# A change to a kernel

A Trainium2 kernel in raw Bass. Each change is traced through the code before it is run; then its result is given, and at the end why.

## The inputs

The reference program's inputs, by name, type and shape:

~~~text
x: float32 [2, 256, 512]
ctx_4096: float32 [2, 512, 512]
L0_xattn_x1_scale: float32 [1]
L0_xattn_x1_zp: float32 [1]
L0_xattn_x2_scale: float32 [1]
L0_xattn_x2_zp: float32 [1]
L0_ffn_c1_w: float32 [16, 512]
L0_ffn_c2_w: float32 [1792, 16]
L0_ffn_w1: float32 [1792, 512]
L0_ffn_w2t: float32 [1792, 512]
L1_xattn_Wq: float32 [512, 4096]
L1_xattn_bq: float32 [4096]
L1_xattn_Wkv: float32 [512, 2048]
L1_xattn_bkv: float32 [2048]
L1_xattn_Wo: float32 [4096, 512]
L1_xattn_bo: float32 [512]
L1_ffn_route_w: float32 [8, 512]
L1_ffn_A: float32 [8, 16, 512]
L1_ffn_Bw: float32 [8, 512, 16]
~~~

## The kernel

This version passes the check below. Parts that the changes do not touch are left out, as marked.

~~~python
from contextlib import ExitStack
import concourse.bass as bass
from concourse import mybir
ALU = mybir.AluOpType
ACT = mybir.ActivationFunctionType
AX_X = mybir.AxisListType.X
F32 = mybir.dt.float32
F32R = mybir.dt.float32r
BF16 = mybir.dt.bfloat16
P = 128
BATCH, SEQ, DIM, CTX = 2, 256, 512, 512
TOK = BATCH * SEQ
TT = TOK // P
KD = DIM // P
MT = CTX // P
INTER, BLK, RANK = 1792, 32, 16
CHUNK = 256
NCHUNK = INTER // CHUNK
CI = CHUNK // P
NHEAD, NKV, HDIM = 32, 8, 128
G = NHEAD // NKV
EXP, ER = 8, 128
EPS = 1e-5
QMAX = 255.0
CENTRE = 128.0
ROUND = 1.5 * 2.0 ** 23
SCALE = 1.0 / HDIM ** 0.5
RING = 5
UNITS = 16
def xattn_ffn_kernel(nc: bass.Bass, x_in, ctx_in, s1_in, z1_in, s2_in, z2_in, c1_in, c2_in, w1_in, w2_in,
                     wq_in, bq_in, wkv_in, bkv_in, wo_in, bo_in, route_in, a_in, bw_in, out):
    with ExitStack() as ctx:
        def sbuf(stack, name, shape, dt):
            return stack.enter_context(nc.sbuf_tensor(name, shape, dt))
        def pair(stack, name, shape):
            return (sbuf(stack, name + "_hi", shape, F32R), sbuf(stack, name + "_lo", shape, F32R))
        def sem(name):
            return ctx.enter_context(nc.semaphore(name))
        x = sbuf(ctx, "x", [P, TT, DIM], F32)
        ctxT = pair(ctx, "ctxT", [P, KD, BATCH * CTX])
        xT = pair(ctx, "xT", [P, KD, TOK])
# ... lines 42 to 48 left out
        bias_v = sbuf(ctx, "bias_v", [P, 1], F32)
# ... lines 50 to 61 left out
        neg_max = sbuf(ctx, "neg_max", [P, UNITS], F32)
        neg_bias = sbuf(ctx, "neg_bias", [P, UNITS], F32)
        exp_sum = sbuf(ctx, "exp_sum", [P, UNITS], F32)
        exp_inv = sbuf(ctx, "exp_inv", [P, UNITS], F32)
        w_raw = sbuf(ctx, "w_raw", [P, RING, 512], F32)
        wk = pair(ctx, "wk", [P, KD, HDIM])
        wv = pair(ctx, "wv", [P, KD, HDIM])
# ... lines 69 to 118 left out
        wo = pair(ctx, "wo", [P, G, DIM])
        prob = sbuf(ctx, "prob", [P, 4, CTX], F32)
        probT = [pair(ctx, f"probT{i}", [P, MT, 512]) for i in range(2)]
        o = pair(ctx, "o", [P, G, TOK])
        bank = [ctx.enter_context(nc.psum_tensor(f"bank{i}", [P, 512], F32)) for i in range(8)]
# ... lines 124 to 126 left out
        ld_w = [sem(f"ld_ring{s}") for s in range(RING)]
# ... lines 128 to 147 left out
        w_hi, w_lo = sem("w_hi"), sem("w_lo")
        proj_made, proj_hi, proj_read = sem("proj_made"), sem("proj_hi"), sem("proj_read")
        bias_set, bv_set = sem("bias_set"), sem("bv_set")
        s_made, max_made, exp_made, inv_made, prob_made = (
            sem(n) for n in ("s_made", "max_made", "exp_made", "inv_made", "prob_made"))
        nb_made = sem("nb_made")
        pT_made, pT_hi, pT_lo = sem("pT_made"), sem("pT_hi"), sem("pT_lo")
        o_made, o_hi, o_lo = sem("o_made"), sem("o_hi"), sem("o_lo")
        wo_made, wo_added = sem("wo_made"), sem("wo_added")
# ... lines 157 to 161 left out
        wq_cols = wq_in.rearrange("(k p) n -> k p n", p=P)
        wkv_cols = wkv_in.rearrange("(k p) n -> p k n", p=P)
        wo_rows = wo_in.rearrange("(g j p) d -> g j p d", j=G, p=P)
        def mm3(dst, left, right, start, stop, sl=None, sr=None):
            nc.tensor.matmul(dst, left(0), right(0), start=start, stop=False)
            nc.tensor.matmul(dst, left(0), right(1), start=False, stop=False)
            return nc.tensor.matmul(dst, left(1), right(0), start=False, stop=stop)
        block = ctx.enter_context(nc.Block())
        @block.sync
        def _(sp):
            for i, src in enumerate((s1_in, s2_in, z1_in, z2_in)):
                sp.dma_start(scal[:, i:i + 1], src.rearrange("(a n) -> a n", a=1).to_broadcast([P, 1])).then_inc(ld_scal, 16)
            sp.dma_start(x[:, :, :], x_rows).then_inc(ld_x, 16)
            for b in range(BATCH):
                sp.dma_start(ctx_raw[:, b * MT:(b + 1) * MT, :], ctx_rows[b]).then_inc(ld_ctx[b], 16)
            sp.dma_start(c2_raw[:, :, :], c2_in.rearrange("(i p) r -> p i r", p=P)).then_inc(ld_c2, 16)
            sp.wait_ge(pool_const, 1)
# ... lines 179 to 185 left out
            def weight(n, src, slot, shaped=False):
                if not isinstance(n, int) or n >= RING:
                    sp.wait_ge(w_lo, n - RING + 1)
                dst = w_raw[:, slot, :]
                if shaped:
                    dst = dst.rearrange("p (k n) -> p k n", k=KD)
                sp.dma_start(dst, src).then_inc(ld_w[slot], 16)
            def projection_weights(n0, s0, g):
                weight(n0, wkv_cols[:, :, bass.ts(g, HDIM)], s0 % RING, True)
                weight(n0 + 1, wkv_cols[:, :, bass.ds(g * HDIM + NKV * HDIM, HDIM)], (s0 + 1) % RING, True)
                for kk in range(KD):
                    weight(n0 + 2 + kk, wq_cols[kk, :, bass.ts(g, G * HDIM)], (s0 + 2 + kk) % RING)
            projection_weights(0, 0, 0)
            with sp.Fori(1, NCHUNK) as c:
# ... lines 200 to 202 left out
                sp.dma_start(w2_raw[:, :, :], w2_rows[c]).then_inc(ld_w2, 16)
            def out_weights(n0, s0, g):
                for j in range(G):
                    weight(n0 + j, wo_rows[g, j], (s0 + j) % RING)
            with sp.Fori(0, NKV - 1) as g:
                out_weights(6 + 10 * g, 6, g)
                projection_weights(10 + 10 * g, 10, g + 1)
            out_weights(6 + 10 * (NKV - 1), 6, NKV - 1)
            sp.wait_ge(proj_made, 10 * NKV)
            sp.dma_start(a_raw[:, :], a_in.rearrange("e r d -> (e r) d")).then_inc(ld_last, 16)
            sp.dma_start(r_raw[:, :], route_in).then_inc(ld_last, 16)
# ... lines 214 to 221 left out
        def _(pool):
# ... lines 223 to 228 left out
            nc.gpsimd.iota(desc[:, :, :], pattern=[[0, 16], [-1, BLK]], base=BLK, channel_multiplier=0,
                           allow_small_or_imprecise_dtypes=True).then_inc(pool_const, 1)
            nc.gpsimd.iota(desc8[:, :, :], pattern=[[0, TT], [-1, EXP]], base=EXP, channel_multiplier=0,
                           allow_small_or_imprecise_dtypes=True).then_inc(pool_const, 1)
            pool.wait_ge(pool_const, 3)
            nc.gpsimd.tensor_copy(ident_b[:, :], ident[:, :]).then_inc(pool_const, 1)
            def low_half(n, slot_count, slot, dst_hi, dst_lo, shaped=False):
                pool.wait_ge(w_hi, n + 1)
                src = w_raw[:, slot, :]
                if shaped:
                    src = src.rearrange("p (k n) -> p k n", k=KD)
                nc.gpsimd.tensor_tensor(dst_lo, src, dst_hi, ALU.subtract).then_inc(w_lo, 1)
            def projection_low(n0, s0):
                low_half(n0, None, s0 % RING, wk[0][:, :, :], wk[1][:, :, :], True)
                low_half(n0 + 1, None, (s0 + 1) % RING, wv[0][:, :, :], wv[1][:, :, :], True)
                for kk in range(KD):
                    low_half(n0 + 2 + kk, None, (s0 + 2 + kk) % RING, wq[0][:, kk, :], wq[1][:, kk, :])
            projection_low(0, 0)
            with pool.Fori(0, NCHUNK) as c:
                pool.wait_ge(w2_hi, c + 1)
                nc.gpsimd.tensor_tensor(w2[1][:, :, :], w2_raw[:, :, :], w2[0][:, :, :], ALU.subtract).then_inc(w2_lo, 1)
            def normalise(g, u):
                pool.wait_ge(inv_made, UNITS * g + u + 1)
                nc.gpsimd.tensor_tensor(prob[:, u % 4, :], prob[:, u % 4, :], exp_inv[:, u:u + 1].to_broadcast([P, CTX]),
                                        ALU.mult).then_inc(prob_made, 1)
            def group(g, last):
                n0 = 6 + 10 * g
                for u in range(UNITS):
                    normalise(g, u)
                    if 2 <= u < 6:
                        j = u - 2
                        low_half(n0 + j, None, (6 + j) % RING, wo[0][:, j, :], wo[1][:, j, :])
                    if last:
                        continue
                    if u == 6:
                        low_half(n0 + 4, None, 10 % RING, wk[0][:, :, :], wk[1][:, :, :], True)
                    if u == 7:
                        low_half(n0 + 5, None, 11 % RING, wv[0][:, :, :], wv[1][:, :, :], True)
                    if 8 <= u < 12:
                        kk = u - 8
                        low_half(n0 + 6 + kk, None, (12 + kk) % RING, wq[0][:, kk, :], wq[1][:, kk, :])
            with pool.Fori(0, NKV - 1) as g:
                group(g, False)
            group(NKV - 1, True)
        @block.tensor
        def _(pe):
# ... lines 275 to 322 left out
            def x_transposed(n):
                for kk in range(KD):
                    if kk >= 2:
                        pe.wait_ge(xT_lo, KD * n + kk - 1)
                    for t in range(TT):
                        if kk == 0:
                            pe.wait_ge(xn_made, TT * (n + 1) + t + 1)
                        ins = nc.tensor.transpose(bank[kk % 2][:, t * P:(t + 1) * P], xn[:, t, kk * P:(kk + 1) * P],
                                                  ident[:, :])
                    ins.then_inc(xT_made, 1)
# ... lines 333 to 339 left out
            def transpose_w1(c):
                pe.wait_ge(ld_w1, 16 * (c + 1))
                for part in range(2):
                    if not isinstance(c, int) or c >= 1:
                        pe.wait_ge(h_masked, 4 * c - 1 + part)
                    for kk in range(2):
                        for i in range(CI):
                            ins = nc.tensor.transpose(bank[1 + part][:, kk * CHUNK + i * P:kk * CHUNK + (i + 1) * P],
                                                      w1_raw[:, i, (2 * part + kk) * P:(2 * part + kk + 1) * P], ident[:, :])
                    ins.then_inc(w1T_made, 1)
            def inter(c, half):
                if half == 1:
                    pe.wait_ge(oh_step, 10 * c + 5)
                elif not isinstance(c, int) or c >= 1:
                    pe.wait_ge(oh_step, 10 * c)
                for t in range(2 * half, 2 * half + 2):
                    ins = nc.tensor.matmul(bank[0][:, (t % 2) * CHUNK:(t % 2 + 1) * CHUNK], t_stack[:, t * P:(t + 1) * P],
                                           c2_stack[:, bass.ts(c, CHUNK)], start=True, stop=True)
                ins.then_inc(inter_made, 1)
            def transpose_h(c, t):
                pe.wait_ge(h_masked, 4 * c + t + 1)
                if t >= 1:
                    pe.wait_ge(hT_lo, 4 * c + t)
                for i in range(CI):
                    ins = nc.tensor.transpose(bank[3][:, i * P:(i + 1) * P], h[:, t % 2, i * P:(i + 1) * P], ident[:, :])
                ins.then_inc(hT_made, 1)
            def down(c, t, first, last):
                pe.wait_ge(hT_lo, 4 * c + t + 1)
                for i in range(CI):
                    ins = mm3(bank[4 + t][:, :], lambda s: hT[s][:, i, t * P:(t + 1) * P], lambda s: w2[s][:, i, :],
                              first and i == 0, last and i == CI - 1)
                ins.then_inc(y_made, 1)
            def chunk(c, first, last):
                pe.wait_ge(w1T_lo, 2 * (c + 1))
                for t in range(TT):
                    if t >= 2:
                        pe.wait_ge(h_masked, 4 * c + t - 1)
                    for kk in range(KD):
                        ins = mm3(bank[1 + t % 2][:, 0:CHUNK], lambda s: xT[s][:, kk, t * P:(t + 1) * P],
                                  lambda s: w1T[s][:, kk, :], kk == 0, kk == KD - 1)
                    ins.then_inc(h_made, 1)
                    if t >= 1:
                        transpose_h(c, t - 1)
                if not last:
                    transpose_w1(c + 1)
                    inter(c + 1, 0)
                pe.wait_ge(w2_lo, c + 1)
                down(c, 0, first, last)
                transpose_h(c, 3)
                down(c, 1, first, last)
                if not last:
                    inter(c + 1, 1)
                down(c, 2, first, last)
                down(c, 3, first, last)
# ... lines 394 to 399 left out
            with pe.Fori(1, NCHUNK - 1) as c:
                chunk(c, False, False)
            chunk(NCHUNK - 1, False, True)
            def project(idx, base, wo_base, out_ap, left, right, first_set):
                if idx >= 2:
                    pe.wait_ge(proj_read, base + idx - 1)
                else:
                    pe.wait_ge(wo_added, wo_base + 3 + idx)
                for kk in range(KD):
                    ins = mm3(out_ap, lambda s: left(s, kk), lambda s: right(s, kk), kk == 0, kk == KD - 1)
                ins.then_inc(proj_made, 1)
            def project_k(b, base, wb):
                project(b, base, wb, bank[6 + b][:, :], lambda s, kk: wk[s][:, kk, :],
                        lambda s, kk: ctxT[s][:, kk, b * CTX:(b + 1) * CTX], False)
            def project_vT(b, base, wb):
                project(2 + b, base, wb, bank[6 + b][:, :], lambda s, kk: wv[s][:, kk, :],
                        lambda s, kk: ctxT[s][:, kk, b * CTX:(b + 1) * CTX], False)
            def project_q(head, base, wb):
                idx = 4 if head == 0 else 6 + head
                project(idx, base, wb, bank[6 + idx % 2][:, :], lambda s, kk: wq[s][:, kk, head * HDIM:(head + 1) * HDIM],
                        lambda s, kk: xT[s][:, kk, :], False)
            def transpose_v(b, base):
                pe.wait_ge(proj_read, base + 4 + b)
                for m in range(MT):
                    ins = nc.tensor.transpose(bank[6 + (5 + b) % 2][:, m * P:(m + 1) * P],
                                              vT[:, b * CTX + m * P:b * CTX + (m + 1) * P], ident[:, :])
                ins.then_inc(proj_made, 1)
            def weights_ready(n):
                pe.wait_ge(w_lo, n)
            weights_ready(2)
            project_k(0, 0, 1)
            project_k(1, 0, 0)
            project_vT(0, 0, 0)
            project_vT(1, 0, 0)
            x_transposed(1)
            weights_ready(6)
            pe.wait_ge(xT_lo, 2 * KD)
            project_q(0, 0, 0)
            transpose_v(0, 0)
            transpose_v(1, 0)
            for head in range(1, G):
                project_q(head, 0, 0)
            def scores(g, u):
                quad, j = u // 4, u % 4
                b, head, lt = quad // 2, 2 * (quad % 2) + j // 2, j % 2
                if lt == 0 and b == 0:
                    pe.wait_ge(proj_read, 10 * g + (5 if head == 0 else 7 + head))
                if u >= 2:
                    pe.wait_ge(exp_made, UNITS * g + u - 1)
                at = b * SEQ + lt * P
                mm3(bank[u % 2][:, :], lambda s: q[s][:, head, at:at + P], lambda s: k[s][:, b * CTX:(b + 1) * CTX],
                    True, True).then_inc(s_made, 1)
            def transpose_p(g, u):
                pe.wait_ge(prob_made, UNITS * g + u + 1)
                if u >= 2:
                    pe.wait_ge(pT_lo, UNITS * g + u - 1)
                for m in range(MT):
                    ins = nc.tensor.transpose(bank[2 + u % 2][:, m * P:(m + 1) * P], prob[:, u % 4, m * P:(m + 1) * P],
                                              ident[:, :])
                ins.then_inc(pT_made, 1)
            def values(g, quad):
                b = quad // 2
                pe.wait_ge(pT_lo, UNITS * g + 4 * quad + 4)
                if quad >= 1:
                    pe.wait_ge(o_lo, 4 * g + quad)
                for m in range(MT):
                    ins = mm3(bank[4][:, :], lambda s: v[s][:, b * MT + m, :], lambda s: probT[quad % 2][s][:, m, :],
                              m == 0, m == MT - 1)
                ins.then_inc(o_made, 1)
            def output(g, t, last):
                pe.wait_ge(o_lo, 4 * g + 4)
                if t < 2:
                    pe.wait_ge(proj_read, 10 * NKV if last else 10 * g + 19 + t)
                else:
                    pe.wait_ge(wo_added, 4 * g + 4 + t - 1)
                for j in range(G):
                    ins = mm3(bank[6 + t % 2][:, :], lambda s: o[s][:, j, t * P:(t + 1) * P], lambda s: wo[s][:, j, :],
                              j == 0, j == G - 1)
                ins.then_inc(wo_made, 1)
            def group(g, last):
                base, wb = 10 * g + 10, 4 * g
                for u in range(UNITS):
                    scores(g, u)
                    if u >= 3:
                        transpose_p(g, u - 3)
                    if u >= 7 and u % 4 == 3:
                        values(g, (u - 7) // 4)
                transpose_p(g, 13)
                if not last:
                    weights_ready(16 + 10 * g)
                    project_k(0, base, wb)
                transpose_p(g, 14)
                transpose_p(g, 15)
                if not last:
                    project_k(1, base, wb)
                values(g, 3)
                if not last:
                    project_vT(0, base, wb)
                    project_vT(1, base, wb)
                    project_q(0, base, wb)
                    transpose_v(0, base)
                    transpose_v(1, base)
                    for head in range(1, G):
                        project_q(head, base, wb)
                else:
                    weights_ready(10 + 10 * g)
                for t in range(TT):
                    output(g, t, last)
            with pe.Fori(0, NKV - 1) as g:
# ... lines 509 to 546 left out
        def _(act):
            def root(n):
                act.wait_ge(var_made, n + 1)
                nc.scalar.activation(ln_b[:, :], ln_a[:, :], ACT.Sqrt).then_inc(sqrt_made, 1)
            root(0)
            act.wait_ge(c1T_made, 1)
            nc.scalar.copy(c1T[0][:, :, :].rearrange("p k n -> p (k n)"), bank[2][:, :]).then_inc(c1T_hi, 1)
            for b4 in range(4):
                at, n = 512 * b4, min(512, INTER - 512 * b4)
                act.wait_ge(c2_made, b4 + 1)
                nc.scalar.copy(c2_stack[:, at:at + n], bank[3 + b4][:, 0:n]).then_inc(c2_hi, 1)
            act.wait_ge(bias_made, 1)
            nc.scalar.copy(bias_all[:, :], bank[7][:, 0:48]).then_inc(bias_read, 1)
            for t in range(TT):
                act.wait_ge(xq_made, t + 1)
                nc.scalar.copy(xqT[:, :, t * P:(t + 1) * P],
                               bank[t % 2][:, 0:256].bitcast(BF16).rearrange("p (k n) -> p k n", k=KD)).then_inc(xqT_read, 1)
            root(1)
            for n in range(2 * KD):
                act.wait_ge(ctxT_made, n + 1)
                b, kk = n // KD, n % KD
                nc.scalar.copy(ctxT[0][:, kk, b * CTX:(b + 1) * CTX], bank[n % 2][:, :]).then_inc(ctxT_hi, 1)
            def x_high(n):
                for kk in range(KD):
                    act.wait_ge(xT_made, KD * n + kk + 1)
                    nc.scalar.copy(xT[0][:, kk, :], bank[kk % 2][:, :]).then_inc(xT_hi, 1)
            x_high(0)
            act.wait_ge(t_made, 1)
            nc.scalar.copy(t_stack[:, :], bank[2][:, :]).then_inc(t_hi, 1)
            def w1_high(c):
                for part in range(2):
                    act.wait_ge(w1T_made, 2 * c + part + 1)
                    nc.scalar.copy(w1T[0][:, 2 * part:2 * part + 2, :],
                                   bank[1 + part][:, :].rearrange("p (k n) -> p k n", k=2)).then_inc(w1T_hi, 1)
            def h_high(c, t):
                act.wait_ge(hT_made, 4 * c + t + 1)
                nc.scalar.copy(hT[0][:, :, t * P:(t + 1) * P],
                               bank[3][:, 0:CHUNK].rearrange("p (i n) -> p i n", i=CI)).then_inc(hT_hi, 1)
            def chunk(c, last):
                for t in range(TT - 1):
                    h_high(c, t)
                if not last:
                    w1_high(c + 1)
                h_high(c, TT - 1)
# ... lines 591 to 594 left out
            def k_high(s, b):
                if b == 0:
                    act.wait_ge(bias_set, 2 * s + 2)
                act.wait_ge(proj_made, 10 * s + b + 1)
                nc.scalar.activation(k[0][:, b * CTX:(b + 1) * CTX], bank[6 + b][:, :], ACT.Identity,
                                     bias=bias_k[:, 0:1]).then_inc(proj_hi, 1)
            def q_high(s, head):
                idx = 4 if head == 0 else 6 + head
                act.wait_ge(proj_made, 10 * s + idx + 1)
                nc.scalar.activation(q[0][:, head, :], bank[6 + idx % 2][:, :], ACT.Identity,
                                     bias=bias_q[:, head:head + 1]).then_inc(proj_hi, 1)
            def v_high(s, b):
                act.wait_ge(proj_made, 10 * s + 6 + b)
                nc.scalar.copy(v[0][:, b * MT:(b + 1) * MT, :],
                               bank[6 + (5 + b) % 2][:, :].rearrange("p (m d) -> p m d", m=MT)).then_inc(proj_hi, 1)
            k_high(0, 0)
            k_high(0, 1)
# ... lines 612 to 617 left out
                q_high(0, head)
            def exponentials(g, u):
                act.wait_ge(max_made, UNITS * g + u + 1)
                nc.scalar.activation(prob[:, u % 4, :], bank[u % 2][:, :], ACT.Exp, bias=neg_bias[:, u:u + 1],
                                     scale=SCALE, accum_out=exp_sum[:, u:u + 1]).then_inc(exp_made, 1)
            def p_high(g, u):
                quad, j = u // 4, u % 4
                if quad >= 2 and j == 0:
                    act.wait_ge(o_made, 4 * g + quad - 1)
                act.wait_ge(pT_made, UNITS * g + u + 1)
                nc.scalar.copy(probT[quad % 2][0][:, :, j * P:(j + 1) * P],
                               bank[2 + u % 2][:, :].rearrange("p (m n) -> p m n", m=MT)).then_inc(pT_hi, 1)
            def o_high(g, quad):
                b, hp = quad // 2, quad % 2
                if quad == 0:
                    act.wait_ge(bv_set, g + 1)
                act.wait_ge(o_made, 4 * g + quad + 1)
                nc.scalar.activation(o[0][:, 2 * hp:2 * hp + 2, b * SEQ:(b + 1) * SEQ],
                                     bank[4][:, :].rearrange("p (h n) -> p h n", h=2), ACT.Identity,
                                     bias=bias_v[:, 0:1]).then_inc(o_hi, 1)
            def group(g, last):
                for u in range(UNITS):
                    if u >= 3:
                        p_high(g, u - 3)
                    exponentials(g, u)
                    if u in (9, 13):
                        o_high(g, (u - 9) // 4)
                p_high(g, 13)
                o_high(g, 2)
                if not last:
                    k_high(g + 1, 0)
                p_high(g, 14)
                p_high(g, 15)
                if not last:
                    k_high(g + 1, 1)
                o_high(g, 3)
                if not last:
                    q_high(g + 1, 0)
                    v_high(g + 1, 0)
                    v_high(g + 1, 1)
                    for head in range(1, G):
                        q_high(g + 1, head)
# ... lines 660 to 676 left out
        def _(dve):
            steps = [0]
            def link(ins):
                steps[0] += 1
                ins.then_inc(dve_step, 1)
                dve.wait_ge(dve_step, steps[0])
            def note(ins):
                steps[0] += 1
                ins.then_inc(dve_step, 1)
            def noted():
                dve.wait_ge(dve_step, steps[0])
# ... lines 688 to 718 left out
            def quantise(work, to, scale, zero):
                link(nc.vector.tensor_scalar(work, work, scale, zero, ALU.mult, ALU.add))
                link(nc.vector.tensor_scalar(work, work, 0.0, QMAX, ALU.max, ALU.min))
                return nc.vector.tensor_scalar(to, work, ROUND, ROUND + CENTRE, ALU.add, ALU.subtract)
# ... lines 723 to 767 left out
            for n in range(2 * KD):
                b, kk = n // KD, n % KD
                dve.wait_ge(ctxT_hi, n + 1)
                nc.vector.tensor_tensor(ctxT[1][:, kk, b * CTX:(b + 1) * CTX], bank[n % 2][:, :],
                                        ctxT[0][:, kk, b * CTX:(b + 1) * CTX], ALU.subtract).then_inc(ctxT_lo, 1)
            def x_low(n):
                for kk in range(KD):
                    dve.wait_ge(xT_hi, KD * n + kk + 1)
                    nc.vector.tensor_tensor(xT[1][:, kk, :], bank[kk % 2][:, :], xT[0][:, kk, :], ALU.subtract)\
                        .then_inc(xT_lo, 1)
            x_low(0)
            def weight_high(n, slot_turn, slot, dst, shaped=False):
                dve.wait_ge(ld_w[slot], 16 * slot_turn)
                src = w_raw[:, slot, :]
                if shaped:
                    src = src.rearrange("p (k n) -> p k n", k=KD)
                nc.vector.tensor_copy(dst, src).then_inc(w_hi, 1)
            weight_high(0, 1, 0, wk[0][:, :, :], True)
            weight_high(1, 1, 1, wv[0][:, :, :], True)
            for kk in range(3):
                weight_high(2 + kk, 1, 2 + kk, wq[0][:, kk, :])
            dve.wait_ge(t_hi, 1)
            nc.vector.scalar_tensor_tensor(t_stack[:, :], t_stack[:, :], neg_lo_t[:, 0:1], bank[2][:, :],
                                           ALU.mult, ALU.add).then_inc(t_lo, 1)
            def w1_low(c):
                for part in range(2):
                    dve.wait_ge(w1T_hi, 2 * c + part + 1)
                    nc.vector.tensor_tensor(w1T[1][:, 2 * part:2 * part + 2, :],
                                            bank[1 + part][:, :].rearrange("p (k n) -> p k n", k=2),
                                            w1T[0][:, 2 * part:2 * part + 2, :], ALU.subtract).then_inc(w1T_lo, 1)
            def first_maxima(c, half):
                s0 = 10 * c + 5 * half
                scores = bank[0][:, :].rearrange("p (n j) -> p n j", j=BLK)
                dve.wait_ge(inter_made, 2 * c + half + 1)
                nc.vector.tensor_reduce(oh_max[:, :], scores, AX_X, ALU.max).then_inc(oh_step, 1)
                dve.wait_ge(oh_step, s0 + 1)
                nc.vector.tensor_tensor(oh_eq[:, :, :], scores, oh_max[:, :].unsqueeze(2).to_broadcast([P, 16, BLK]),
                                        ALU.is_equal).then_inc(oh_step, 1)
                dve.wait_ge(oh_step, s0 + 2)
                nc.vector.tensor_tensor(oh_key[:, :, :], oh_eq[:, :, :], desc[:, :, :], ALU.mult).then_inc(oh_step, 1)
                dve.wait_ge(oh_step, s0 + 3)
                nc.vector.tensor_reduce(oh_first[:, :], oh_key[:, :, :], AX_X, ALU.max).then_inc(oh_step, 1)
                dve.wait_ge(oh_step, s0 + 4)
                nc.vector.tensor_tensor(one_hot[:, 2 * half:2 * half + 2, :].rearrange("p t (n j) -> p (t n) j", j=BLK),
                                        oh_key[:, :, :], oh_first[:, :].unsqueeze(2).to_broadcast([P, 16, BLK]),
                                        ALU.is_equal).then_inc(oh_step, 1)
            def mask(c, t):
                dve.wait_ge(h_made, 4 * c + t + 1)
                if t >= 2:
                    dve.wait_ge(hT_made, 4 * c + t - 1)
                nc.vector.scalar_tensor_tensor(h[:, t % 2, :], bank[1 + t % 2][:, 0:CHUNK], 0.0, one_hot[:, t, :],
                                               ALU.max, ALU.mult).then_inc(h_masked, 1)
            def h_low(c, t):
                dve.wait_ge(hT_hi, 4 * c + t + 1)
                nc.vector.tensor_tensor(hT[1][:, :, t * P:(t + 1) * P],
                                        bank[3][:, 0:CHUNK].rearrange("p (i n) -> p i n", i=CI),
                                        hT[0][:, :, t * P:(t + 1) * P], ALU.subtract).then_inc(hT_lo, 1)
            def chunk(c, first, last):
                dve.wait_ge(oh_step, 10 * c + 10)
                mask(c, 0)
                if not first:
                    dve.wait_ge(y_made, 4 * c)
                dve.wait_ge(ld_w2, 16 * (c + 1))
                nc.vector.tensor_copy(w2[0][:, :, :], w2_raw[:, :, :]).then_inc(w2_hi, 1)
                mask(c, 1)
                h_low(c, 0)
                mask(c, 2)
                h_low(c, 1)
                mask(c, 3)
                h_low(c, 2)
                if not last:
                    w1_low(c + 1)
                    first_maxima(c + 1, 0)
                h_low(c, 3)
                if not last:
                    first_maxima(c + 1, 1)
            w1_low(0)
            first_maxima(0, 0)
            first_maxima(0, 1)
            weight_high(5, 2, 0, wq[0][:, 3, :])
            chunk(0, True, False)
            with dve.Fori(1, NCHUNK - 1) as c:
                chunk(c, False, False)
            chunk(NCHUNK - 1, False, True)
            for t in range(TT):
                dve.wait_ge(y_made, 4 * (NCHUNK - 1) + t + 1)
                nc.vector.tensor_tensor(x[:, t, :], bank[4 + t][:, :], x[:, t, :], ALU.add).then_inc(wo_added, 1)
            def set_biases(s):
                nc.vector.tensor_copy(bias_q[:, :], bias_all[:, bass.ds(G * s, G)]).then_inc(bias_set, 1)
                nc.vector.tensor_copy(bias_k[:, :], bias_all[:, bass.ds(NHEAD + s, 1)]).then_inc(bias_set, 1)
            def k_low(s, b):
                if b == 0:
                    dve.wait_ge(bias_set, 2 * s + 2)
                dve.wait_ge(proj_hi, 8 * s + b + 1)
                nc.vector.scalar_tensor_tensor(k[1][:, b * CTX:(b + 1) * CTX], bank[6 + b][:, :], bias_k[:, 0:1],
                                               k[0][:, b * CTX:(b + 1) * CTX], ALU.add, ALU.subtract).then_inc(proj_read, 1)
            def vT_copy(s, b):
                dve.wait_ge(proj_made, 10 * s + 3 + b)
                nc.vector.tensor_copy(vT[:, b * CTX:(b + 1) * CTX], bank[6 + b][:, :]).then_inc(proj_read, 1)
            def q_low(s, head):
                idx = 4 if head == 0 else 6 + head
                dve.wait_ge(proj_hi, 8 * s + (3 if head == 0 else 5 + head))
                nc.vector.scalar_tensor_tensor(q[1][:, head, :], bank[6 + idx % 2][:, :], bias_q[:, head:head + 1],
                                               q[0][:, head, :], ALU.add, ALU.subtract).then_inc(proj_read, 1)
            def v_low(s, b):
                dve.wait_ge(proj_hi, 8 * s + 4 + b)
                nc.vector.tensor_tensor(v[1][:, b * MT:(b + 1) * MT, :],
                                        bank[6 + (5 + b) % 2][:, :].rearrange("p (m d) -> p m d", m=MT),
                                        v[0][:, b * MT:(b + 1) * MT, :], ALU.subtract).then_inc(proj_read, 1)
# ... lines 877 to 893 left out
                q_low(0, head)
            def row_max(g, u):
                dve.wait_ge(s_made, UNITS * g + u + 1)
                nc.vector.tensor_reduce(neg_max[:, u:u + 1], bank[u % 2][:, :], AX_X, ALU.max, negate=True).then_inc(nb_made, 1)
                dve.wait_ge(nb_made, UNITS * g + u + 1)
                nc.vector.tensor_scalar(neg_bias[:, u:u + 1], neg_max[:, u:u + 1], SCALE, None, ALU.mult).then_inc(max_made, 1)
            def inverse(g, u):
                dve.wait_ge(exp_made, UNITS * g + u + 1)
                nc.vector.reciprocal(exp_inv[:, u:u + 1], exp_sum[:, u:u + 1]).then_inc(inv_made, 1)
            def p_low(g, u):
                quad, j = u // 4, u % 4
                dve.wait_ge(pT_hi, UNITS * g + u + 1)
                nc.vector.tensor_tensor(probT[quad % 2][1][:, :, j * P:(j + 1) * P],
                                        bank[2 + u % 2][:, :].rearrange("p (m n) -> p m n", m=MT),
                                        probT[quad % 2][0][:, :, j * P:(j + 1) * P], ALU.subtract).then_inc(pT_lo, 1)
            def o_low(g, quad):
                b, hp = quad // 2, quad % 2
                if quad == 0:
                    dve.wait_ge(bv_set, g + 1)
                dve.wait_ge(o_hi, 4 * g + quad + 1)
                at = (slice(None), slice(2 * hp, 2 * hp + 2), slice(b * SEQ, (b + 1) * SEQ))
                nc.vector.scalar_tensor_tensor(o[1][at], bank[4][:, :].rearrange("p (h n) -> p h n", h=2), bias_v[:, 0:1],
                                               o[0][at], ALU.add, ALU.subtract).then_inc(o_lo, 1)
            def group(g, last):
                nc.vector.tensor_copy(bias_v[:, :], bias_all[:, bass.ds(NHEAD + NKV + g, 1)]).then_inc(bv_set, 1)
                n0 = 6 + 10 * g
                for u in range(UNITS):
                    row_max(g, u)
                    if u >= 1:
                        inverse(g, u - 1)
                    if u >= 3:
                        p_low(g, u - 3)
                    if u in (9, 13):
                        o_low(g, (u - 9) // 4)
                    i = u - 1
                    if 0 <= i < (4 if last else 10):
                        dst = (wo[0][:, i, :] if i < 4 else wk[0][:, :, :] if i == 4 else wv[0][:, :, :] if i == 5
                               else wq[0][:, i - 6, :])
                        weight_high(n0 + i, 2 * g + (6 + i) // RING + 1, (6 + i) % RING, dst, i in (4, 5))
                inverse(g, 15)
                p_low(g, 13)
                o_low(g, 2)
                if not last:
                    set_biases(g + 1)
                    k_low(g + 1, 0)
                p_low(g, 14)
                p_low(g, 15)
                if not last:
                    k_low(g + 1, 1)
                o_low(g, 3)
                if not last:
                    vT_copy(g + 1, 0)
                    vT_copy(g + 1, 1)
                    q_low(g + 1, 0)
                    v_low(g + 1, 0)
                    v_low(g + 1, 1)
                    for head in range(1, G):
                        q_low(g + 1, head)
                for t in range(TT):
                    dve.wait_ge(wo_added, 4 * g + t + 1)
                    dve.wait_ge(wo_made, 4 * g + t + 1)
                    nc.vector.tensor_tensor(x[:, t, :], bank[6 + t % 2][:, :], x[:, t, :], ALU.add).then_inc(wo_added, 1)
# ... lines 956 to 983 left out
_INS = ["x", "ctx_4096", "L0_xattn_x1_scale", "L0_xattn_x1_zp", "L0_xattn_x2_scale", "L0_xattn_x2_zp", "L0_ffn_c1_w",
        "L0_ffn_c2_w", "L0_ffn_w1", "L0_ffn_w2t", "L1_xattn_Wq", "L1_xattn_bq", "L1_xattn_Wkv", "L1_xattn_bkv",
        "L1_xattn_Wo", "L1_xattn_bo", "L1_ffn_route_w", "L1_ffn_A", "L1_ffn_Bw"]
_OUTS = [((BATCH, SEQ, DIM), "float32")]
def kernel(**inputs):
# ... lines 989 to 994 left out
    for name in _INS:
        a = _np.ascontiguousarray(inputs[name])
        arrays[f"in_{name}_dram"] = a
        args.append(nc.dram_tensor(f"in_{name}_dram", a.shape, _mybir.dt.from_np(a.dtype), kind="ExternalInput").ap())
    for i, (shape, dtype) in enumerate(_OUTS):
        dt = _mybir.dt.from_np(_np.dtype(dtype))
        args.append(nc.dram_tensor(f"out_{i}_dram", shape, dt, kind="ExternalOutput").ap())
# ... lines 1002 to 1006 left out
~~~

## The check

Each version is built for the chip and then run in the instruction-level simulator with its race detector on. The run must end, and the outputs must be finite and agree with the reference within bounds. A version can fail by a data race, a semaphore race, a deadlock, NaN or inf, wrong values, a read of memory that it has not written, or a refusal by the build. The simulator fills memory that was never written with NaN and refuses most reads of bytes that still belong to an earlier tile.

## Change 1, to the kernel above

~~~diff
--- before.py
+++ after.py
@@ -162,6 +162,10 @@
         wq_cols = wq_in.rearrange("(k p) n -> k p n", p=P)
         wkv_cols = wkv_in.rearrange("(k p) n -> p k n", p=P)
         wo_rows = wo_in.rearrange("(g j p) d -> g j p d", j=G, p=P)
+        def s_bank(u):
+            return bank[(0, 1, 6, 7)[u % 4]][:, :]
+        def o_bank(quad):
+            return bank[4 + quad % 2][:, :]
         def mm3(dst, left, right, start, stop, sl=None, sr=None):
             nc.tensor.matmul(dst, left(0), right(0), start=start, stop=False)
             nc.tensor.matmul(dst, left(0), right(1), start=False, stop=False)
@@ -205,8 +209,8 @@
                 for j in range(G):
                     weight(n0 + j, wo_rows[g, j], (s0 + j) % RING)
             with sp.Fori(0, NKV - 1) as g:
-                out_weights(6 + 10 * g, 6, g)
-                projection_weights(10 + 10 * g, 10, g + 1)
+                projection_weights(6 + 10 * g, 6, g + 1)
+                out_weights(12 + 10 * g, 12, g)
             out_weights(6 + 10 * (NKV - 1), 6, NKV - 1)
             sp.wait_ge(proj_made, 10 * NKV)
             sp.dma_start(a_raw[:, :], a_in.rearrange("e r d -> (e r) d")).then_inc(ld_last, 16)
@@ -232,17 +236,17 @@
                            allow_small_or_imprecise_dtypes=True).then_inc(pool_const, 1)
             pool.wait_ge(pool_const, 3)
             nc.gpsimd.tensor_copy(ident_b[:, :], ident[:, :]).then_inc(pool_const, 1)
-            def low_half(n, slot_count, slot, dst_hi, dst_lo, shaped=False):
+            def low_half(n, slot, dst_hi, dst_lo, shaped=False):
                 pool.wait_ge(w_hi, n + 1)
                 src = w_raw[:, slot, :]
                 if shaped:
                     src = src.rearrange("p (k n) -> p k n", k=KD)
                 nc.gpsimd.tensor_tensor(dst_lo, src, dst_hi, ALU.subtract).then_inc(w_lo, 1)
             def projection_low(n0, s0):
-                low_half(n0, None, s0 % RING, wk[0][:, :, :], wk[1][:, :, :], True)
-                low_half(n0 + 1, None, (s0 + 1) % RING, wv[0][:, :, :], wv[1][:, :, :], True)
+                low_half(n0, s0 % RING, wk[0][:, :, :], wk[1][:, :, :], True)
+                low_half(n0 + 1, (s0 + 1) % RING, wv[0][:, :, :], wv[1][:, :, :], True)
                 for kk in range(KD):
-                    low_half(n0 + 2 + kk, None, (s0 + 2 + kk) % RING, wq[0][:, kk, :], wq[1][:, kk, :])
+                    low_half(n0 + 2 + kk, (s0 + 2 + kk) % RING, wq[0][:, kk, :], wq[1][:, kk, :])
             projection_low(0, 0)
             with pool.Fori(0, NCHUNK) as c:
                 pool.wait_ge(w2_hi, c + 1)
@@ -252,21 +256,13 @@
                 nc.gpsimd.tensor_tensor(prob[:, u % 4, :], prob[:, u % 4, :], exp_inv[:, u:u + 1].to_broadcast([P, CTX]),
                                         ALU.mult).then_inc(prob_made, 1)
             def group(g, last):
-                n0 = 6 + 10 * g
+                if not last:
+                    projection_low(6 + 10 * g, 6)
                 for u in range(UNITS):
                     normalise(g, u)
-                    if 2 <= u < 6:
-                        j = u - 2
-                        low_half(n0 + j, None, (6 + j) % RING, wo[0][:, j, :], wo[1][:, j, :])
-                    if last:
-                        continue
-                    if u == 6:
-                        low_half(n0 + 4, None, 10 % RING, wk[0][:, :, :], wk[1][:, :, :], True)
-                    if u == 7:
-                        low_half(n0 + 5, None, 11 % RING, wv[0][:, :, :], wv[1][:, :, :], True)
-                    if 8 <= u < 12:
-                        kk = u - 8
-                        low_half(n0 + 6 + kk, None, (12 + kk) % RING, wq[0][:, kk, :], wq[1][:, kk, :])
+                at = 6 if last else 12
+                for j in range(G):
+                    low_half(at + 10 * g + j, (at + j) % RING, wo[0][:, j, :], wo[1][:, j, :])
             with pool.Fori(0, NKV - 1) as g:
                 group(g, False)
             group(NKV - 1, True)
@@ -400,24 +396,26 @@
             with pe.Fori(1, NCHUNK - 1) as c:
                 chunk(c, False, False)
             chunk(NCHUNK - 1, False, True)
-            def project(idx, base, wo_base, out_ap, left, right, first_set):
+            def project(idx, base, g, out_ap, left, right):
                 if idx >= 2:
                     pe.wait_ge(proj_read, base + idx - 1)
+                elif g is None:
+                    pe.wait_ge(wo_added, 3 + idx)
                 else:
-                    pe.wait_ge(wo_added, wo_base + 3 + idx)
+                    pe.wait_ge(exp_made, UNITS * g + 15 + idx)
                 for kk in range(KD):
                     ins = mm3(out_ap, lambda s: left(s, kk), lambda s: right(s, kk), kk == 0, kk == KD - 1)
                 ins.then_inc(proj_made, 1)
-            def project_k(b, base, wb):
-                project(b, base, wb, bank[6 + b][:, :], lambda s, kk: wk[s][:, kk, :],
-                        lambda s, kk: ctxT[s][:, kk, b * CTX:(b + 1) * CTX], False)
-            def project_vT(b, base, wb):
-                project(2 + b, base, wb, bank[6 + b][:, :], lambda s, kk: wv[s][:, kk, :],
-                        lambda s, kk: ctxT[s][:, kk, b * CTX:(b + 1) * CTX], False)
-            def project_q(head, base, wb):
+            def project_k(b, base, g):
+                project(b, base, g, bank[6 + b][:, :], lambda s, kk: wk[s][:, kk, :],
+                        lambda s, kk: ctxT[s][:, kk, b * CTX:(b + 1) * CTX])
+            def project_vT(b, base, g):
+                project(2 + b, base, g, bank[6 + b][:, :], lambda s, kk: wv[s][:, kk, :],
+                        lambda s, kk: ctxT[s][:, kk, b * CTX:(b + 1) * CTX])
+            def project_q(head, base, g):
                 idx = 4 if head == 0 else 6 + head
-                project(idx, base, wb, bank[6 + idx % 2][:, :], lambda s, kk: wq[s][:, kk, head * HDIM:(head + 1) * HDIM],
-                        lambda s, kk: xT[s][:, kk, :], False)
+                project(idx, base, g, bank[6 + idx % 2][:, :], lambda s, kk: wq[s][:, kk, head * HDIM:(head + 1) * HDIM],
+                        lambda s, kk: xT[s][:, kk, :])
             def transpose_v(b, base):
                 pe.wait_ge(proj_read, base + 4 + b)
                 for m in range(MT):
@@ -427,27 +425,29 @@
             def weights_ready(n):
                 pe.wait_ge(w_lo, n)
             weights_ready(2)
-            project_k(0, 0, 1)
-            project_k(1, 0, 0)
-            project_vT(0, 0, 0)
-            project_vT(1, 0, 0)
+            project_k(0, 0, None)
+            project_k(1, 0, None)
+            project_vT(0, 0, None)
+            project_vT(1, 0, None)
             x_transposed(1)
             weights_ready(6)
             pe.wait_ge(xT_lo, 2 * KD)
-            project_q(0, 0, 0)
+            project_q(0, 0, None)
             transpose_v(0, 0)
             transpose_v(1, 0)
             for head in range(1, G):
-                project_q(head, 0, 0)
+                project_q(head, 0, None)
             def scores(g, u):
                 quad, j = u // 4, u % 4
                 b, head, lt = quad // 2, 2 * (quad % 2) + j // 2, j % 2
                 if lt == 0 and b == 0:
                     pe.wait_ge(proj_read, 10 * g + (5 if head == 0 else 7 + head))
-                if u >= 2:
-                    pe.wait_ge(exp_made, UNITS * g + u - 1)
+                if u >= 4:
+                    pe.wait_ge(exp_made, UNITS * g + u - 3)
+                elif u >= 2:
+                    pe.wait_ge(wo_added, 4 * g + 1 + u)
                 at = b * SEQ + lt * P
-                mm3(bank[u % 2][:, :], lambda s: q[s][:, head, at:at + P], lambda s: k[s][:, b * CTX:(b + 1) * CTX],
+                mm3(s_bank(u), lambda s: q[s][:, head, at:at + P], lambda s: k[s][:, b * CTX:(b + 1) * CTX],
                     True, True).then_inc(s_made, 1)
             def transpose_p(g, u):
                 pe.wait_ge(prob_made, UNITS * g + u + 1)
@@ -460,10 +460,10 @@
             def values(g, quad):
                 b = quad // 2
                 pe.wait_ge(pT_lo, UNITS * g + 4 * quad + 4)
-                if quad >= 1:
-                    pe.wait_ge(o_lo, 4 * g + quad)
+                if quad >= 2:
+                    pe.wait_ge(o_lo, 4 * g + quad - 1)
                 for m in range(MT):
-                    ins = mm3(bank[4][:, :], lambda s: v[s][:, b * MT + m, :], lambda s: probT[quad % 2][s][:, m, :],
+                    ins = mm3(o_bank(quad), lambda s: v[s][:, b * MT + m, :], lambda s: probT[quad % 2][s][:, m, :],
                               m == 0, m == MT - 1)
                 ins.then_inc(o_made, 1)
             def output(g, t, last):
@@ -477,7 +477,7 @@
                               j == 0, j == G - 1)
                 ins.then_inc(wo_made, 1)
             def group(g, last):
-                base, wb = 10 * g + 10, 4 * g
+                base = 10 * g + 10
                 for u in range(UNITS):
                     scores(g, u)
                     if u >= 3:
@@ -486,23 +486,22 @@
                         values(g, (u - 7) // 4)
                 transpose_p(g, 13)
                 if not last:
-                    weights_ready(16 + 10 * g)
-                    project_k(0, base, wb)
+                    weights_ready(12 + 10 * g)
+                    project_k(0, base, g)
                 transpose_p(g, 14)
                 transpose_p(g, 15)
                 if not last:
-                    project_k(1, base, wb)
+                    project_k(1, base, g)
                 values(g, 3)
                 if not last:
-                    project_vT(0, base, wb)
-                    project_vT(1, base, wb)
-                    project_q(0, base, wb)
+                    project_vT(0, base, g)
+                    project_vT(1, base, g)
+                    project_q(0, base, g)
                     transpose_v(0, base)
                     transpose_v(1, base)
                     for head in range(1, G):
-                        project_q(head, base, wb)
-                else:
-                    weights_ready(10 + 10 * g)
+                        project_q(head, base, g)
+                weights_ready((10 if last else 16) + 10 * g)
                 for t in range(TT):
                     output(g, t, last)
             with pe.Fori(0, NKV - 1) as g:
@@ -548,6 +547,16 @@
             def root(n):
                 act.wait_ge(var_made, n + 1)
                 nc.scalar.activation(ln_b[:, :], ln_a[:, :], ACT.Sqrt).then_inc(sqrt_made, 1)
+            def weight_high(turn, slot, dst, shaped=False):
+                act.wait_ge(ld_w[slot], 16 * turn)
+                src = w_raw[:, slot, :]
+                if shaped:
+                    src = src.rearrange("p (k n) -> p k n", k=KD)
+                nc.scalar.copy(dst, src).then_inc(w_hi, 1)
+            def projection_high(turns, s0):
+                for i in range(6):
+                    dst = wk[0][:, :, :] if i == 0 else wv[0][:, :, :] if i == 1 else wq[0][:, i - 2, :]
+                    weight_high(turns + (s0 + i) // RING + 1, (s0 + i) % RING, dst, i < 2)
             root(0)
             act.wait_ge(c1T_made, 1)
             nc.scalar.copy(c1T[0][:, :, :].rearrange("p k n -> p (k n)"), bank[2][:, :]).then_inc(c1T_hi, 1)
@@ -561,6 +570,7 @@
                 act.wait_ge(xq_made, t + 1)
                 nc.scalar.copy(xqT[:, :, t * P:(t + 1) * P],
                                bank[t % 2][:, 0:256].bitcast(BF16).rearrange("p (k n) -> p k n", k=KD)).then_inc(xqT_read, 1)
+            projection_high(0, 0)
             root(1)
             for n in range(2 * KD):
                 act.wait_ge(ctxT_made, n + 1)
@@ -618,7 +628,7 @@
                 q_high(0, head)
             def exponentials(g, u):
                 act.wait_ge(max_made, UNITS * g + u + 1)
-                nc.scalar.activation(prob[:, u % 4, :], bank[u % 2][:, :], ACT.Exp, bias=neg_bias[:, u:u + 1],
+                nc.scalar.activation(prob[:, u % 4, :], s_bank(u), ACT.Exp, bias=neg_bias[:, u:u + 1],
                                      scale=SCALE, accum_out=exp_sum[:, u:u + 1]).then_inc(exp_made, 1)
             def p_high(g, u):
                 quad, j = u // 4, u % 4
@@ -633,15 +643,22 @@
                     act.wait_ge(bv_set, g + 1)
                 act.wait_ge(o_made, 4 * g + quad + 1)
                 nc.scalar.activation(o[0][:, 2 * hp:2 * hp + 2, b * SEQ:(b + 1) * SEQ],
-                                     bank[4][:, :].rearrange("p (h n) -> p h n", h=2), ACT.Identity,
+                                     o_bank(quad).rearrange("p (h n) -> p h n", h=2), ACT.Identity,
                                      bias=bias_v[:, 0:1]).then_inc(o_hi, 1)
             def group(g, last):
+                if not last:
+                    act.wait_ge(proj_made, 10 * g + 10)
+                    projection_high(2 * g, 6)
+                at = 6 if last else 12
                 for u in range(UNITS):
+                    if u in (8, 12):
+                        o_high(g, (u - 8) // 4)
                     if u >= 3:
                         p_high(g, u - 3)
                     exponentials(g, u)
-                    if u in (9, 13):
-                        o_high(g, (u - 9) // 4)
+                    if 4 <= u < 8:
+                        j = u - 4
+                        weight_high(2 * g + (at + j) // RING + 1, (at + j) % RING, wo[0][:, j, :])
                 p_high(g, 13)
                 o_high(g, 2)
                 if not last:
@@ -776,16 +793,6 @@
                     nc.vector.tensor_tensor(xT[1][:, kk, :], bank[kk % 2][:, :], xT[0][:, kk, :], ALU.subtract)\
                         .then_inc(xT_lo, 1)
             x_low(0)
-            def weight_high(n, slot_turn, slot, dst, shaped=False):
-                dve.wait_ge(ld_w[slot], 16 * slot_turn)
-                src = w_raw[:, slot, :]
-                if shaped:
-                    src = src.rearrange("p (k n) -> p k n", k=KD)
-                nc.vector.tensor_copy(dst, src).then_inc(w_hi, 1)
-            weight_high(0, 1, 0, wk[0][:, :, :], True)
-            weight_high(1, 1, 1, wv[0][:, :, :], True)
-            for kk in range(3):
-                weight_high(2 + kk, 1, 2 + kk, wq[0][:, kk, :])
             dve.wait_ge(t_hi, 1)
             nc.vector.scalar_tensor_tensor(t_stack[:, :], t_stack[:, :], neg_lo_t[:, 0:1], bank[2][:, :],
                                            ALU.mult, ALU.add).then_inc(t_lo, 1)
@@ -844,7 +851,6 @@
             w1_low(0)
             first_maxima(0, 0)
             first_maxima(0, 1)
-            weight_high(5, 2, 0, wq[0][:, 3, :])
             chunk(0, True, False)
             with dve.Fori(1, NCHUNK - 1) as c:
                 chunk(c, False, False)
@@ -894,7 +900,7 @@
                 q_low(0, head)
             def row_max(g, u):
                 dve.wait_ge(s_made, UNITS * g + u + 1)
-                nc.vector.tensor_reduce(neg_max[:, u:u + 1], bank[u % 2][:, :], AX_X, ALU.max, negate=True).then_inc(nb_made, 1)
+                nc.vector.tensor_reduce(neg_max[:, u:u + 1], s_bank(u), AX_X, ALU.max, negate=True).then_inc(nb_made, 1)
                 dve.wait_ge(nb_made, UNITS * g + u + 1)
                 nc.vector.tensor_scalar(neg_bias[:, u:u + 1], neg_max[:, u:u + 1], SCALE, None, ALU.mult).then_inc(max_made, 1)
             def inverse(g, u):
@@ -912,24 +918,18 @@
                     dve.wait_ge(bv_set, g + 1)
                 dve.wait_ge(o_hi, 4 * g + quad + 1)
                 at = (slice(None), slice(2 * hp, 2 * hp + 2), slice(b * SEQ, (b + 1) * SEQ))
-                nc.vector.scalar_tensor_tensor(o[1][at], bank[4][:, :].rearrange("p (h n) -> p h n", h=2), bias_v[:, 0:1],
+                nc.vector.scalar_tensor_tensor(o[1][at], o_bank(quad).rearrange("p (h n) -> p h n", h=2), bias_v[:, 0:1],
                                                o[0][at], ALU.add, ALU.subtract).then_inc(o_lo, 1)
             def group(g, last):
                 nc.vector.tensor_copy(bias_v[:, :], bias_all[:, bass.ds(NHEAD + NKV + g, 1)]).then_inc(bv_set, 1)
-                n0 = 6 + 10 * g
                 for u in range(UNITS):
                     row_max(g, u)
                     if u >= 1:
                         inverse(g, u - 1)
                     if u >= 3:
                         p_low(g, u - 3)
-                    if u in (9, 13):
-                        o_low(g, (u - 9) // 4)
-                    i = u - 1
-                    if 0 <= i < (4 if last else 10):
-                        dst = (wo[0][:, i, :] if i < 4 else wk[0][:, :, :] if i == 4 else wv[0][:, :, :] if i == 5
-                               else wq[0][:, i - 6, :])
-                        weight_high(n0 + i, 2 * g + (6 + i) // RING + 1, (6 + i) % RING, dst, i in (4, 5))
+                    if u in (8, 12):
+                        o_low(g, (u - 8) // 4)
                 inverse(g, 15)
                 p_low(g, 13)
                 o_low(g, 2)
~~~

### Trace

1. Hunks in order.
- `s_bank(u)` maps scores to banks 0, 1, 6, 7; `o_bank(quad)` maps value sums to banks 4, 5.
- SP: per group, projection weights (n = 6+10g..11+10g) now come before wo rows (n = 12+10g..15+10g); the last group is unchanged at 76..79.
- Pool: `low_half` loses an argument. `projection_low(6 + 10 * g, 6)` runs before the normalise loop, the wo lows after it.
- PE: `project` idx 0 and 1 wait on `exp_made`, or on `wo_added` when `g is None`. `scores` waits change, `values` waits on `o_lo` from quad 2, and `weights_ready` becomes 12+10g, then 16+10g.
- ACT: takes over `weight_high`; `projection_high` runs at the start and at each non-last group head; wo highs run at u = 4..7; `o_high` moves to u = 8, 12.
- DVE: the `weight_high` work is removed, `row_max` reads `s_bank(u)`, `o_low` moves to u = 8, 12.

2. Do the ring numbers agree? Slot is n % 5. For g = 0, n = 6 uses slot 1 and ACT waits `16 * (0 + 6//5 + 1)` = 32, the second load of slot 1. n = 12 uses slot 2, turn 12//5+1 = 3. For g = 6, n = 66 gives turn 12+1+1 = 14 = 66//5+1. In the last group, n = 76 gives turn 14+2 = 16 = 76//5+1. SP, Pool and ACT use one order, so `w_hi` and `w_lo` count consistently.

3. Can the ring stall? SP loads n = 11+10g after `w_lo` 7+10g, which is Pool's low of n = 6+10g at the head of its group. The wo load n = 15+10g needs `w_lo` 11+10g, inside `projection_low`. At the start, n = 5 needs `w_lo` 1, supplied after ACT's first copy. Part of the start-up (lines 179 to 185) is left out. No cycle appears in the printed lines.

4. Are wk, wv, wq overwritten early? `act.wait_ge(proj_made, 10 * g + 10)` precedes the high copies, and all the projections of that round are then complete. Pool follows `w_hi`. For wo, ACT at u = 4 has passed `exponentials(g, 3)`, whose `s_made` comes from a PE matmul after the previous `output`; the Trainium skill's TensorE page says matmuls complete in program order. Pool's wo lows come later still. Closed.

5. Value banks: `values(g, 2)` reuses bank 4 after `o_lo` 4g+1, quad 0's read; quad 3 reuses bank 5 after 4g+2. Across groups, `output` waits `o_lo` 4g+4. The FFN's bank 5 is released by `wo_added` 4, awaited by `project_k(1, 0, None)`. No gap there.

6. Moved `o_high` at u = 8: `values(g, 0)` is issued at u = 7 and needs `pT_lo` 16g+4, from `p_low(3)` at DVE's u = 6. ACT's `p_high(3)` is at its u = 6. `scores(g, 7)` needs `exp_made` 16g+4, already made by ACT. DVE's u = 8 needs `p_high(5)`, which follows `o_high` on ACT, and PE's `transpose_p(5)` does not need `o_low`. No cycle.

7. Score banks from u = 4: `exp_made` 16g+u-3 means the exponential of u-4, last reader of that bank, is complete. `project_k(0)` on bank 6 waits 16g+15 (u = 14, bank 6); `project_k(1)` on bank 7 waits 16g+16. These match.

8. What releases banks 6 and 7 for u = 2 and 3? The line is `pe.wait_ge(wo_added, 4 * g + 1 + u)`. For g >= 1 the values are 4g+3 and 4g+4: the adds of output tiles 2 (bank 6) and 3 (bank 7) of the previous group. Those outputs were the last writers, and tiles 0 and 1 had waited `proj_read` 10(g-1)+19 and +20. So g >= 1 holds.

9. Is g = 0 the same? Its values are 3 and 4. Four increments come from the FFN's `x` adds before any projection, so both waits are already met. Yet `bank[6 + idx % 2]` has since held the first projections. By idx: q0 is 4 (bank 6), v transposes 5 and 6 (banks 7, 6), q1 is 7 (bank 7), q2 is 8 (bank 6), q3 is 9 (bank 7). No `output` lies between them and `scores(0, 0)`.

10. Could the `proj_read` wait in `scores` cover it? The counts needed are 9 for the read of q2 and 10 for q3. PE's last projection, q3, waited `base + idx - 1` = 8. At u = 0, head 0: wait 5. At u = 1 none. At u = 2, quad 0, j = 2, head 1, lt = 0: wait 7+1 = 8. At u = 3, lt = 1: none. The wait for 9 comes only at u = 4 (head 2), and 10 at u = 6.

11. Is there an indirect edge? `scores(0, 0)` and `scores(0, 1)` write banks 0 and 1 with no `exp_made` wait, and `transpose_p` starts at u = 3 only after `scores(0, 3)` is issued. So PE can write bank 6 in `scores(0, 2)` with q2's `q_low(0, 2)`, and ACT's `q_high(0, 2)`, still to read it; `scores(0, 3)` likewise meets q3 on bank 7. DVE lines 877 to 893 are partly left out, but code there cannot make PE wait for a count it never asks for. The Trainium skill's PSUM page says engines meeting in one bank and quadrant at once raise an error, without arbitration. An overwritten bank would also corrupt q2's low half.

12. Remaining place: `nc.scalar.copy` from F32 SBUF into F32R SBUF is legal for ScalarE's ports, and the wk, wv, wq and wo names are still written before they are read.

13. Weighing: the unordered pair in group 0, bank 6 then bank 7, needs no unlucky schedule to be unordered, since no printed wait joins the reader to the writer. Wrong values would only be a consequence. The forecast is a data race at `scores(0, 2)` against the read of the q2 projection.

Verdict before the run: it fails with a data race (chance of passing: 5 in 100).

### Result

The version failed with a data race.

~~~text
PsumBankConflict: PSUM bank conflict (core 0): Activation READ(bank6) and the earlier PE WRITE(bank6) both use PSUM bank 6, partitions 0-31, and nothing orders them: the earlier instruction is PE instruction #890 and engine Activation is only synchronized with PE instructions through #871.
Prior Instruction I-1092 :  PE Matmult wait:S[wo_added]>=R[PE_tmp_1089] out=[dt.float32@bank6_set:[[512, 128], [1, 512]]] in=[dt.float32r@k_hi_set:[[1024, 128], [1, 512]], dt.float32r@q_hi_set+512:[[2048, 128], [1, 128]]] start_tensor_calc=True stop_tensor_calc=False tile_size=(128, 128) tile_position=(0, 0) 
Current Instruction I-2021 : ACT Activation wait:S[proj_made]>=9 out=[dt.float32r@q_hi_set+1024:[[2048, 128], [1, 512]]] in=[dt.float32@bank6_set:[[512, 128], [1, 512]], dt.float32@bias_q_set+2:[[4, 128], [1, 1]], 1, 0] func=ActivationFunctionType.Identity  update:S[proj_hi]++1
~~~

## Trying a fix

Steps 9 to 11 found it. The prior instruction, with q_hi offset 512 and a wait on wo_added, is scores(0, 2); the current one, offset 1024 after proj_made 9, is q_high(0, 2). scores needs proj_read 10g+9 for bank 6 and, for the same slip, 10g+10 for bank 7.

~~~diff
--- before.py
+++ after.py
@@ -447,4 +447,5 @@
                 elif u >= 2:
                     pe.wait_ge(wo_added, 4 * g + 1 + u)
+                    pe.wait_ge(proj_read, 10 * g + 7 + u)
                 at = b * SEQ + lt * P
                 mm3(s_bank(u), lambda s: q[s][:, head, at:at + P], lambda s: k[s][:, b * CTX:(b + 1) * CTX],
~~~

At u = 2 and 3 the added counts are 10g+9 and 10g+10, made by q_low for heads 2 and 3, each after its q_high. Both engines' reads then precede the overwrite. DVE makes these counts before its first row_max, so no cycle appears; for g >= 1 the waits are already met through output. The remaining risk is a fault hidden until now in a later group or in the left-out tail, which reuses banks. Chance of passing: 88 in 100.

The patched version passed the check.

The run confirms that the added wait gives the early score units the order they lacked; it was not run on a chip. It cures the fault and gives up the overlap of units 2 and 3 in group 0 with the last query reads. From g = 1 it adds nothing that `output` has not awaited, so a wait for 10 once before the group loop would also do. That DVE makes both counts before `row_max`, and that the tail "reuses banks", rest partly on left-out lines.

## Why change 1 failed

The rule comes from the message and the Trainium skill's PSUM page: two engines on one bank and quadrant need an order, and the chip does not arbitrate. Before the change, `bank[u % 2]` kept scores on banks 0 and 1, away from the projections' banks. A chip could be harmed too, by collision or an overwritten projection; the 18 matmuls between may often hide it (not run).

The trace in hindsight. Steps 9 to 11 decided it: the stale `wo_added` count, `proj_read` reaching only 8, and no indirect edge. The message shows the ACT reader that step 11 names beside `q_low(0, 2)`. The bank 7 pair at `scores(0, 3)` is the same slip by the printed lines, though no message names it.

Step 9 is false in "before any projection": `project_k(0, 0, None)` waits for only 3, so the fourth add may come later. That both waits are met still holds, through `project_k(1, 0, None)`. Step 5 is inexact in "released by `wo_added` 4": bank 5 holds FFN tile 1, whose add raises `wo_added` to 2; the later wait for 4 covers it, so its conclusion holds.

The patched version passed, which settles, for the simulator, the ring and cycle questions of steps 3 and 6 and the operand question of step 12.

To carry over. When a change gives PSUM banks a new user inside a loop, check the first trip separately: a wait on a counter that earlier phases already raised may be met while another user of the bank is still reading. Name the bank's last user on that trip and wait for a count that is raised only after every earlier use of the bank on another engine.
